# A change to a kernel

A Trainium2 kernel in raw Bass. Each change is traced through the code before it is run; then its result is given, and at the end why.

## The inputs

From the reference program:

~~~python
kernel_name = 'mk_decoder_preln_d1_seqx_r8_6c8fbd'
~~~

The reference program's inputs, by name, type and shape:

~~~text
x: float32 [2, 512, 128]
ctx_1024: float32 [2, 32, 128]
L0_attn_W_qkv: float32 [128, 384]
L0_attn_b_qkv: float32 [384]
L0_attn_W_out: float32 [128, 128]
L0_attn_b_out: float32 [128]
L0_attn_rel_emb_k: float32 [129, 8]
L0_attn_rel_emb_v: float32 [129, 8]
L0_xattn_conv_w: float32 [4, 128, 128]
L0_xattn_conv_b: float32 [128]
L0_ffn_Wq: float32 [128, 128]
L0_ffn_Wk_c: float32 [128, 32]
L0_ffn_Wv_c: float32 [128, 32]
L0_ffn_Wk: float32 [32, 128]
L0_ffn_Wv: float32 [32, 128]
L0_ffn_Wo: float32 [128, 128]
L0_ffn_W_shared_in: float32 [128, 512]
L0_ffn_W_shared_out: float32 [256, 128]
L0_ffn_W1_shared: float32 [128, 512]
L0_ffn_W2_experts: float32 [8, 256, 128]
L0_ffn_Wg_gate: float32 [128, 2]
L0_ffn_We_gate: float32 [128, 8]
L0_ffn_group_bias: float32 [2]
L0_ffn_expert_bias: float32 [8]
L0_ffn_norm1_w: float32 [128]
L0_ffn_norm2_w: float32 [128]
~~~

## The kernel

This version passes the check below. Parts that the changes do not touch are left out, as marked.

~~~python
from contextlib import ExitStack
import concourse.bass as bass
from concourse import mybir
F32 = mybir.dt.float32
BF16 = mybir.dt.bfloat16
ALU = mybir.AluOpType
ACT = mybir.ActivationFunctionType
AX_X = mybir.AxisListType.X
P = 128
B, S, D, H = 2, 512, 128, 16
HD = D // H
NT = B * S // P
IT = S // P
TOK = B * S
R = 64
SLOTS = 6
KR = HD * SLOTS
PR = 64 + KR
Q_PARTS = (0, 1, 2, 0, 0, 1)
K_PARTS = (0, 0, 0, 1, 2, 1)
EXT = 512
ZERO = 255
VW = HD + 1
DC, HID, NE, NG = 32, 256, 8, 2
EPG = NE // NG
LN_EPS, RMS_EPS = 1e-5, 1e-6
Q_SCALE = float(HD) ** -0.5
Q = 64
STEPS = S // Q
CH = 8
BB = 16
XB = (3, 7)
V_ACT = (0, 1, 2, 3)
V_DVE = tuple(q for q in range(4) if q not in V_ACT)
LEAD = 28
SILU_FIRST = 2
HID_FIRST = 3
FIRST_BIAS = 24
HI_AT = 0
M_LEAD = 4
CTX, RATE = 32, 4
CONV = CTX // RATE
C_BQ, C_BK, C_LO, C_HI = range(4)
R_BV, R_LO, R_HI, R_BOUT, R_CONV, R_N1, R_N2 = range(7)
def slots_of(s):
    it, half = divmod(s, 2)
    ja = min(max(it if half else it - 1, 0), IT - 2)
    rest = [j for j in range(IT) if j not in (ja, ja + 1)]
    return [(ja, 0), (ja + 1, 0)] + [(j, 1 if j < ja else 2) for j in rest]
def shared_bank_units():
    units, count = [], {}
    def add(n, kind, args, sem, k=1):
        count[sem] = count.get(sem, 0) + k
        units.append((n, kind, args, sem, count[sem]))
    of_tile = {it: [("s", (IT * b + it, p, e)) if r is None else ("r", (IT * b + it, r, e))
                    for b in range(B) for p, r in [(p, None) for p in range(H // 2)] + [(None, r) for r in range(3)]
                    for e in range(2)] for it in range(IT)}
    plan = [(-1, u) for u in of_tile[0]] + [(-1, ("m", (0,)))]
    for it in range(1, IT):
        first = 0 if it == 1 else 2 * CH * (it - 1) - M_LEAD
        last = 2 * CH * it - M_LEAD
        us = of_tile[it]
        plan += [(first + k * (last - first) // len(us), u) for k, u in enumerate(us)] + [(last, ("m", (it,)))]
    for s_ in range(STEPS):
        plan += [(CH * (s_ + 1) + 2 + 3 * u, ("v", (s_, u))) for u in range(2)]
    for n, (kind, args) in sorted(plan, key=lambda x: x[0]):
        add(n, kind, args, {"s": "m_done", "r": "r_done", "m": "mT_ready", "v": "crel_ready"}[kind], 4 if kind == "v" else 1)
    return units
def build(nc, t):
    with ExitStack() as ctx:
        def sb(name, shape, dt=F32):
            return ctx.enter_context(nc.sbuf_tensor(name, shape, dt))
# ... lines 73 to 75 left out
        q_op = sb("q_op", [P, 2, H // 2, TOK], BF16)
# ... lines 77 to 80 left out
        rel_k = sb("rel_k", [P, EXT], BF16)
        ctxT = sb("ctxT", [P, CH, S])
        p_out = sb("p_out", [P, 2, 4, P])
        crel = sb("crel", [HD, Q, B * H])
        ident = sb("ident", [P, P])
# ... lines 86 to 94 left out
        m_qk = sb("m_qk", [P, NT, H])
        m_rel = sb("m_rel", [P, NT, H])
        neg_m = sb("neg_m", [P, NT, H])
# ... lines 98 to 108 left out
        neg_mT = sb("neg_mT", [H, B * P], BF16)
# ... lines 110 to 113 left out
        w_so = wide[:, 1536:1792].rearrange("p (k o) -> p k o", k=2)
        w_2 = wide[:, 1792:3840].rearrange("p (k n) -> p k n", k=2)
# ... lines 116 to 123 left out
        hid = [arena[:, 2048 * n:2048 + 2048 * n].rearrange("p (k t) -> p k t", k=2) for n in range(2)]
# ... lines 125 to 136 left out
        gsc = arena[:, 8192:9216]
        ps = ctx.enter_context(nc.psum_tensor("ps", [P, 8, 512], F32))
        units = shared_bank_units()
        names = """x_psum ld_x ld_w ld_rel ld_one ln_var ln_std ln_out xT_psum xT_ready
        q_psum k_psum v_psum f_ready cols_ready rows_ready q_split k_split lo_split hi_split lo_ready hi_ready relv_ready v_ready vf_ready
        scr_q scr_k scr_lo scr_hi scr_rel op_q op_k op_lo op_hi rel_zero rel_ready rel_split
        s_psum m_done r_psum r_done negm_ready mT_psum mT_ready m_rows pv_zero
        bias_psum bias_ready st_psum z_ready zexp_done oexp_done pv_done vrel_psum crel_ready
        crel_added ctx_ready ctx_tr ctx_norm cn_psum cn_ready y_psum x_added xb_ready
        ld_wide ld_spare ld_ctx shift_in shift1 shift_done memT_psum memT_ready comp_psum comp_ready
        x2_ready sw_ready lat_psum lat_ready q2_psum k2_psum v2_psum v2_ready rot_done part_ready rope_psum latk_psum latv_psum latk_ready latv_ready
        t_psum t_done n_ready nT_psum nT_ready n_rows n_rows_odd out_ready g_psum g_exp g_pv g_ctx g_nfree
        sq_done rms_var rms_std rms_done gate_psum g_sub g_soft e_sub e_soft gate_done a_psum silu_done hid_ready y3_psum
        y3_done sq2_done dve pool out_done v_one""".split()
        sm = {n: ctx.enter_context(nc.semaphore(n)) for n in names}
        block = ctx.enter_context(nc.Block())
        def row_of(h, b):
            return H * (h % 2) + 2 * (h // 2) + b
        def units_of(n):
            return [(k, *u[1:]) for k, u in enumerate(units) if u[0] == n]
        @block.sync
        def _(sp):
            sp.dma_start(x[:, :, :], t["x"].rearrange("b (t p) d -> p (b t) d", p=P)).then_inc(sm["ld_x"], 16)
            sp.dma_start(ident[:, :], t["ident"]).then_inc(sm["ld_w"], 16)
            sp.dma_start(w_qkv[:, :], t["w_qkv"]).then_inc(sm["ld_w"], 16)
            sp.dma_start(cols[:, 0:4], t["cols"]).then_inc(sm["ld_w"], 16)
# ... lines 163 to 165 left out
            zeros = lambda r, n: bass.AP(t["zeros"].tensor, 0, [[0, r], [1, n]])
            sp.dma_start(k_op[PR:PR + 1, :, :, :].rearrange("o a b c -> o (a b c)"), t["ones"]).then_inc(sm["ld_one"], 16)
            sp.dma_start(k_op[KR:64, :, :, :].rearrange("o a b c -> o (a b c)"), zeros(64 - KR, 3 * (H // 2) * TOK)).then_inc(sm["ld_one"], 16)
            for e, (r0, r1) in enumerate(((KR, PR), (0, 64))):
                sp.dma_start(q_op[r0:r1, e, :, :].rearrange("o b c -> o (b c)"), zeros(r1 - r0, (H // 2) * TOK)).then_inc(sm["ld_one"], 16)
            sp.dma_start(rel_k[:, :], bass.AP(t["zeros"].tensor, 0, [[0, P], [1, EXT]])).then_inc(sm["rel_zero"], 16)
            def write_parts(n, parts, done, val, scr, cols_=slice(0, TOK)):
                sp.wait_ge(sm[done], val)
                sp.dma_start(t["scr"][n][:, :, cols_], parts[:, :, cols_]).then_inc(sm[scr], 16)
            def read_rows(n, dst, scr, val, op, c0=0, w=TOK):
                sp.wait_ge(sm[scr], val)
                for e in range(2):
                    src = bass.AP(t["scr"].tensor, n * P * SLOTS * TOK + e * KR * TOK + c0,
                                  [[TOK, KR], [2 * KR * TOK, H // 2], [1, w]])
                    sp.dma_start((dst[64 * e:64 * e + KR, e] if op == "op_q" else dst[64 * e:64 * e + KR])[:, :, c0:c0 + w], src).then_inc(sm[op], 16)
            wq = lambda b: write_parts(0, parts_q, "q_split", b + 1, "scr_q", slice(b * S, b * S + S))
            wk = lambda b: write_parts(1, parts_k, "k_split", b + 1, "scr_k", slice(b * S, b * S + S))
# ... lines 183 to 195 left out
            for u in range(2):
                sp.dma_start(rel_k[64 * u:64 * u + KR, :],
                             t["scr_rel"].rearrange("d s n -> (d s) n")).then_inc(sm["rel_ready"], 16)
            rk(1)
            write_parts(3, parts_hi, "hi_split", 1, "scr_hi")
            sp.dma_start(rel_v[:, :], bass.AP(t["relv_ext"].tensor, 0, [[HD, P], [1, 384 * HD]])
                         ).then_inc(sm["relv_ready"], 16)
            read_rows(3, k_op[:, 2], "scr_hi", 16, "op_hi")
            write_parts(2, parts_lo, "lo_split", 1, "scr_lo")
            read_rows(2, k_op[:, 1], "scr_lo", 16, "op_lo")
            for it in range(IT):
                sp.wait_ge(sm["mT_ready"], it + 1)
                for e in range(2):
                    dst = q_op[PR:PR + 1, e, :, :].rearrange("o p (b t) -> o p b t", b=B)[:, :, :, it * P:it * P + P]
                    sp.dma_start(dst, neg_mT[8 * e:8 * e + 8, :].rearrange("p (b t) -> p b t", b=B)).then_inc(sm["m_rows"], 16)
            sp.wait_ge(sm["st_psum"], 2 * STEPS * CH)
            sp.dma_start(w_conv, t["w_conv"].rearrange("r i o -> i r o")).then_inc(sm["ld_wide"], 16)
            sp.dma_start(w_in[0], t["w_sin"]).then_inc(sm["ld_wide"], 16)
            sp.dma_start(w_in[1], t["w_1"]).then_inc(sm["ld_wide"], 16)
            sp.dma_start(w_so, t["w_so"].rearrange("(k i) o -> i k o", i=P)).then_inc(sm["ld_wide"], 16)
            for k in range(2):
                sp.dma_start(w_2[:, k, :].rearrange("p (e o) -> p e o", e=NE),
                             t["w_2"].rearrange("e (k i) o -> k i e o", i=P)[k]).then_inc(sm["ld_wide"], 16)
            for dst, name in ((cos, "cos"), (sin, "sin"), (w_q, "w_q"), (w_o, "w_o"), (w_kc, "w_kc"), (w_vc, "w_vc"),
                              (w_k, "w_k"), (w_v, "w_v"), (w_gate[:, 0:NG], "w_gg"), (w_gate[:, NG:], "w_ge")):
                sp.dma_start(dst, t[name]).then_inc(sm["ld_spare"], 16)
            for dst, name, n in ((b_gate[:, 0:NG], "b_gg", NG), (b_gate[:, NG:], "b_ge", NE), (tri, "tri", 16)):
                sp.dma_start(dst, bass.AP(t[name].tensor, 0, [[0, P], [1, n]])).then_inc(sm["ld_spare"], 16)
            sp.wait_ge(sm["ctx_tr"], NT)
            sp.dma_start(shifted[P - CTX:P, 3:NT:4, :], t["ctx"].rearrange("b t d -> t b d")).then_inc(sm["shift_in"], 16)
# ... lines 226 to 232 left out
            for b in range(B):
                sp.dma_start(shifted[P - CONV:P, IT * b + 1, :], comp[CONV * b:CONV * b + CONV, :]).then_inc(sm["shift_in"], 16)
            for b in range(B):
                bs = slice(b * S, b * S + S)
# ... lines 237 to 240 left out
            for n in range(B * 4):
                b, g = divmod(n, 4)
                sp.wait_ge(sm["nT_ready"], n + 1)
                for e in range(2):
                    sp.dma_start(q_op[PR:PR + 1, e, 2 * g:2 * g + 2, b * S:b * S + S],
                                 nm_T[2 * e:2 * e + 2, n % 2, :]).then_inc(sm["n_rows" if n % 2 == 0 else "n_rows_odd"], 16)
            for tt in range(NT):
                b, it = divmod(tt, IT)
# ... lines 249 to 254 left out
            def link(ins):
                chain[0] += 1
                ins.then_inc(sm["pool"], 1)
                pool.wait_ge(sm["pool"], chain[0])
# ... lines 259 to 303 left out
        def _(act):
            def ln_sqrt(n):
                act.wait_ge(sm["ln_var"], n + 1)
                act.activation(std[:, :], var[:, :], ACT.Sqrt).then_inc(sm["ln_std"], 1)
            def copy_xT(n):
                for c in range(2):
                    act.wait_ge(sm["xT_psum"], NT * n + 4 * c + 4)
                    act.activation(xnT[:, 512 * c:512 * c + 512], ps[:, c, :], ACT.Identity).then_inc(sm["xT_ready"], 1)
            ln_sqrt(0)
            copy_xT(0)
            act.wait_ge(sm["cols_ready"], 1)
            def operand(n, o, src, bias, scale, cs, done):
                act.activation(f32_of[n][:, cs], src, ACT.Identity, bias=bias, scale=scale).then_inc(sm[done], 1)
                act.activation(o[:, 0, cs], src, ACT.Identity, bias=bias, scale=scale).then_inc(sm[done], 1)
            for b in range(B):
                cs = slice(b * S, b * S + S)
# ... lines 320 to 325 left out
            act.wait_ge(sm["v_psum"], 1)
            act.activation(v_f32, ps[:, 0:2, :].rearrange("p a b -> p (a b)"), ACT.Identity).then_inc(sm["vf_ready"], 1)
            operand(2, parts_lo, k_psum, cols[:, 5:6], 1.0, slice(0, TOK), "lo_ready")
            def bias_evac(s, k):
# ... lines 330 to 334 left out
                act.activation(band[:, s % 3, :, col:col + BB],
                               ps[:, 4, :].rearrange("p (i h) -> p h i", i=BB), ACT.Identity).then_inc(sm["bias_ready"], 1)
            last_v = {u[2][0]: k for k, u in enumerate(units) if u[1] == "v"}
            def copy_units(n):
                for k, kind, a, sem, val in units_of(n):
                    if kind == "m":
                        act.wait_ge(sm["x_psum"], k + 1)
                        if a[0] >= 1:
                            act.wait_ge(sm["m_rows"], 32 * a[0])
                        act.activation(neg_mT[:, :], ps[0:H, XB[k % 2], 0:B * P], ACT.Identity).then_inc(sm[sem], 1)
                    if kind == "v" and V_ACT:
                        act.wait_ge(sm["x_psum"], k + 1)
                        s, u = a
                        if s >= 1:
                            act.wait_ge(sm["crel_added"], s)
                        for q in V_ACT:
                            i0 = 16 * q + 8 * u
                            act.activation(crel[:, i0:i0 + 8, :].rearrange("d i h -> d (i h)"), ps[32 * q:32 * q + HD, XB[k % 2], 0:256],
                                           ACT.Identity).then_inc(sm[sem], 1)
            act.wait_ge(sm["hi_split"], 1)
            for k in range(CH):
                bias_evac(0, k)
            copy_units(-1)
            act.wait_ge(sm["scr_hi"], 16)
            act.wait_ge(sm["scr_lo"], 16)
            for n in range(STEPS * CH + 2 * CH):
                s, c = divmod(n, CH)
                g, b = divmod(c, 2)
                if s < STEPS:
                    act.wait_ge(sm["st_psum"], 2 * n + 2)
                    if n >= 2:
                        act.wait_ge(sm["pv_done"], n - 1)
                    act.activation(p_out[:, n % 2, :, :].rearrange("p (a e) c -> p e a c", e=2),
                                   ps[:, (2 * n + 1) % 3, :].rearrange("p (e a c) -> p e a c", e=2, a=2), ACT.Exp
# ... lines 369 to 376 left out
            def copy_ctxn(k, tt):
                act.wait_ge(sm["cn_psum"], NT * k + tt + 1)
                act.activation(xnT[:, tt * P:tt * P + P], ps[:, 2 + tt % 2, 0:P], ACT.Identity).then_inc(sm["cn_ready"], 1)
            def tile_sqrt(n, tt):
                act.wait_ge(sm["ln_var"], 1 + NT * n + tt + 1)
                act.activation(std[:, tt:tt + 1], var[:, tt:tt + 1], ACT.Sqrt).then_inc(sm["ln_std"], 1)
# ... lines 383 to 388 left out
            def rms_sqrt(k, tt):
                act.wait_ge(sm["rms_var"], NT * k + tt + 1)
                act.activation(std[:, tt:tt + 1], var[:, tt:tt + 1], ACT.Sqrt).then_inc(sm["rms_std"], 1)
# ... lines 392 to 401 left out
            def latent(kind, b):
                act.wait_ge(sm["latk_psum" if kind == 0 else "latv_psum"], b + 1)
                act.activation(latT[kind][:, b * S:b * S + S], ps[0:DC, (4, 1)[b], :], ACT.Identity
                               ).then_inc(sm["latk_ready" if kind == 0 else "latv_ready"], 1)
            def first_part(n, b):
                act.wait_ge(sm["rot_done"], 2 * b + n + 1)
                for slot in (0, 3, 4) if n == 0 else (0, 1, 2):
                    act.activation(parts2[n][:, slot, b * S:b * S + S], f32_of[n][:, b * S:b * S + S], ACT.Identity
                                   ).then_inc(sm["part_ready"], 1)
# ... lines 411 to 441 left out
            def silu_of(n):
                act.wait_ge(sm["a_psum"], n + 1)
                if n >= 4:
                    act.wait_ge(sm["hid_ready"], n - 3)
                act.activation(silu[:, n % 4, :], ps[:, 2 * (n % 3), :], ACT.Silu).then_inc(sm["silu_done"], 1)
# ... lines 447 to 463 left out
        def _(dve):
            chain = [0]
            def link(ins):
                chain[0] += 1
                ins.then_inc(sm["dve"], 1)
                dve.wait_ge(sm["dve"], chain[0])
# ... lines 470 to 508 left out
            def take_unit(k, kind, a, sem, val):
                bank = XB[k % 2]
                if kind == "s":
                    tt, p, e = a
                    dve.wait_ge(sm["x_psum"], k + 1)
                    dve.tensor_reduce(m_qk[:, tt, 8 * e + p:8 * e + p + 1], ps[:, bank, :], AX_X, ALU.max).then_inc(sm[sem], 1)
                if kind == "r":
                    tt, r, e = a
                    nh = min(3, H // 2 - 3 * r)
                    dve.wait_ge(sm["x_psum"], k + 1)
                    dve.tensor_reduce(m_rel[:, tt, 8 * e + 3 * r:8 * e + 3 * r + nh],
                                      ps[:, bank, 0:nh * (2 * R + 1)].rearrange("p (h c) -> p h c", h=nh),
                                      AX_X, ALU.max).then_inc(sm[sem], 1)
                if kind == "m":
                    it = a[0]
                    dve.wait_ge(sm["r_done"], 12 * (it + 1))
                    dve.wait_ge(sm["m_done"], 32 * (it + 1))
                    dve.scalar_tensor_tensor(neg_m[:, it:NT:IT, :], m_qk[:, it:NT:IT, :], -1.0, m_rel[:, it:NT:IT, :],
                                             ALU.mult, ALU.subtract).then_inc(sm["negm_ready"], 1)
                if kind == "v" and V_DVE:
                    dve.wait_ge(sm["x_psum"], k + 1)
                    s, u = a
                    if s >= 1:
                        dve.wait_ge(sm["crel_added"], s)
                    for q in V_DVE:
                        i0 = 16 * q + 8 * u
                        dve.tensor_copy(crel[:, i0:i0 + 8, :].rearrange("d i h -> d (i h)"), ps[32 * q:32 * q + HD, bank, 0:256]
                                        ).then_inc(sm[sem], 1)
            def ctx_evac(s):
                dve.wait_ge(sm["crel_added"], s + 1)
                if s == 0:
                    dve.wait_ge(sm["lo_split"], 1)
                dve.tensor_copy(ctxT[:, :, Q * s:Q * s + Q], ps[:, 5 + s % 2, :].rearrange("p (c i) -> p c i", i=Q)
                                ).then_inc(sm["ctx_ready"], 1)
            for u in units_of(-1):
                if u[0] == HI_AT:
                    dve.wait_ge(sm["hi_ready"], 2)
                    split_rest(f32_of[3], parts_hi, slot_of(K_PARTS), rest_dve, "hi_split")
                    dve.wait_ge(sm["lo_ready"], 2)
                    dve.memset(ps[:, 5:7, :], 0.0).then_inc(sm["pv_zero"], 1)
                take_unit(*u)
            for n in range(STEPS * CH + 2 * CH):
                s, c = divmod(n, CH)
                g, b = divmod(c, 2)
                if c == 1 and s >= 2:
                    ctx_evac(s - 2)
                us = units_of(n)
                if s < STEPS:
                    dve.wait_ge(sm["st_psum"], 2 * n + 1)
                    if c in (0, 4):
                        dve.wait_ge(sm["bias_ready"], CH * (s + 1))
                    z = band[:, s % 3, :, :].rearrange("p (e k b) c -> p e k b c", e=2, b=B)[:, :, 2 * g:2 * g + 2, b, :]
                    dve.tensor_tensor(z, ps[:, 2 * n % 3, :].rearrange("p (e a c) -> p e a c", e=2, a=2), z, ALU.add
# ... lines 562 to 564 left out
            def ln_stats(tt):
                link(dve.bn_stats(stats[:, tt, :], x[:, tt, :]))
                link(dve.bn_aggr(mv[:, tt, :], stats[:, tt, :]))
                dve.tensor_scalar(var[:, tt:tt + 1], mv[:, tt, 1:2], LN_EPS, None, ALU.add).then_inc(sm["ln_var"], 1)
            def ln_norm(n, tt):
                dve.wait_ge(sm["ln_std"], 1 + NT * n + tt + 1)
                link(dve.reciprocal(rstd[:, tt:tt + 1], std[:, tt:tt + 1]))
                dve.tensor_scalar(xn[:, tt, :], x[:, tt, :], mv[:, tt, 0:1], rstd[:, tt:tt + 1],
                                  ALU.subtract, ALU.mult).then_inc(sm["ln_out"], 1)
            def rms_var(k, tt):
                dve.wait_ge(sm["sq_done"], NT * k + tt + 1)
                dve.tensor_scalar(var[:, tt:tt + 1], mv[:, tt, k:k + 1], 1.0 / D, RMS_EPS, ALU.mult, ALU.add).then_inc(sm["rms_var"], 1)
            def rms_out(k, tt):
                dve.wait_ge(sm["rms_std"], NT * k + tt + 1)
                link(dve.reciprocal(rstd[:, tt:tt + 1], std[:, tt:tt + 1]))
                dst, gain, done = ((xn, R_N1, "ln_out"), (shifted, R_N2, "rms_done"))[k]
                dve.scalar_tensor_tensor(dst[:, tt, :], xn[:, tt, :], rstd[:, tt:tt + 1], rows[:, gain, :], ALU.mult, ALU.mult
                                         ).then_inc(sm[done], 1)
            def attn_finish(k, dst, resid, later):
                for tt in range(NT + max(later)):
                    if tt < NT:
                        dve.wait_ge(sm["ctx_tr"], NT * k + tt + 1)
                        src = ps[:, tt % 2, :].rearrange("p (h r) -> p h r", r=32)
                        link(dve.reciprocal(rsum[:, tt % 2, :], src[:, :, HD]))
                        rs = rsum[:, tt % 2, :]
                        dve.tensor_tensor(dst[:, tt, :].rearrange("p (h d) -> p h d", d=HD), src[:, :, 0:HD],
                                          bass.AP(rs.tensor, rs.offset, [[2 * H, P], [1, H], [0, HD]]), ALU.mult
                                          ).then_inc(sm["ctx_norm"], 1)
                    if tt == 0 and k == 0:
                        dve.wait_ge(sm["xb_ready"], 1)
                    if 3 <= tt < NT + 3:
                        dve.wait_ge(sm["y_psum"], NT * k + tt - 2)
                        dve.tensor_tensor(resid[:, tt - 3, :], ps[:, 4 + (tt - 3) % 2, 0:P], resid[:, tt - 3, :], ALU.add
                                          ).then_inc(sm["x_added"], 1)
                    for lag, step in sorted(later.items()):
                        if 0 <= tt - lag < NT:
                            step(tt - lag)
            def after_add(tt):
                dve.wait_ge(sm["x_added"], tt + 1)
                ln_stats(tt)
# ... lines 605 to 644 left out
            for j in range(-LEAD, 128 + 10):
                su = j + LEAD
                if su < 128:
# ... lines 648 to 653 left out
                    if k == 15:
                        dve.wait_ge(sm["t_done"], 16 * m + 16)
                        dve.tensor_scalar(neg_m[:, IT * b:IT * b + IT, 4 * g:4 * g + 4], m_qk[:, IT * b:IT * b + IT, 4 * g:4 * g + 4],
                                          -1.0, None, ALU.mult).then_inc(sm["n_ready"], 1)
                if j >= 21 and (j - 21) % 16 == 0:
                    n = (j - 21) // 16
                    b, g = divmod(n, 4)
                    dve.wait_ge(sm["g_pv"], 4 * n + 4)
                    dve.tensor_copy(ctxT[:, 2 * g + b, :], ps[:, 6, :]).then_inc(sm["g_ctx"], 1)
            attn_finish(1, ctxn, xn, {5: lambda u: rms_var(0, u), 6: lambda u: rms_out(0, u)})
            def cut(a, n, w=1):
                v = gsc[:, a:a + NT * n * w]
                return v.rearrange("p (t n) -> p t n", n=n) if w == 1 else v.rearrange("p (t n w) -> p t n w", n=n, w=w)
            def spread(v, n):
                return bass.AP(v.tensor, v.offset, [v.ap[0], v.ap[1], [0, n]])
            def hidden(n):
                c, w, k = n // 4, (n // 2) % 2, n % 2
                dve.wait_ge(sm["silu_done"], n + 1)
                dve.tensor_tensor(hid[w][:, k, c * 512:c * 512 + 512], ps[:, 2 * (n % 3) + 1, :], silu[:, n % 4, :], ALU.mult
                                  ).then_inc(sm["hid_ready"], 1)
            for n in range(SILU_FIRST):
                hidden(n)
# ... lines 676 to 715 left out
            dve.tensor_tensor(gate[:, :, 0:4], keep, spread(first, 4), ALU.mult)
            link(dve.tensor_tensor(gate[:, :, 4:8], keep, spread(second, 4), ALU.mult))
            for n in range(HID_FIRST, 8):
                hidden(n)
            def combine(tt):
                dve.wait_ge(sm["y3_psum"], tt + 1)
                b0 = 3 * (tt % 2)
                expert = lambda e: ps[:, b0 + e // 4, (e % 4) * D:(e % 4) * D + D]
                acc, acc2 = xn[:, tt, :], odd_sum[:, tt % 2, :]
                def link2(ins):
                    chain[0] += 1
                    ins.then_inc(sm["dve"], 1)
                    dve.wait_ge(sm["dve"], chain[0] - 1)
                link2(dve.tensor_tensor(acc, ps[:, b0 + 2, 0:D], acc, ALU.add))
                link2(dve.tensor_scalar(acc2, expert(1), gate[:, tt, 1:2], None, ALU.mult))
                for e in (0, 3, 2, 5, 4, 7):
                    a = acc2 if e % 2 else acc
                    link2(dve.scalar_tensor_tensor(a, expert(e), gate[:, tt, e:e + 1], a, ALU.mult, ALU.add))
                link(dve.scalar_tensor_tensor(acc, expert(6), gate[:, tt, 6:7], acc, ALU.mult, ALU.add))
                dve.tensor_tensor(acc, acc, acc2, ALU.add).then_inc(sm["y3_done"], 1)
            for tt in range(NT + 1):
                if tt < NT:
# ... lines 738 to 743 left out
        def _(pe):
            def transpose_x(n):
                for tt in range(NT):
                    pe.wait_ge(sm["ln_out"], NT * n + tt + 1)
                    pe.transpose(ps[:, tt // 4, (tt % 4) * P:(tt % 4) * P + P], xn[:, tt, :], ident[:, :]).then_inc(sm["xT_psum"], 1)
            pe.wait_ge(sm["ld_w"], 80)
            transpose_x(0)
# ... lines 751 to 759 left out
            def fill_unit(k, kind, a, sem, val):
                bank = XB[k % 2]
                if k >= 2:
                    pe.wait_ge(sm[units[k - 2][3]], units[k - 2][4])
                if kind == "s":
                    tt, p, e = a
                    b = tt // IT
                    i = pe.matmul(ps[:, bank, :], q_op[0:PR, e, p, tt * P:tt * P + P], k_op[0:PR, 0, p, b * S:b * S + S], start=True, stop=True)
                if kind == "r":
                    tt, r, e = a
                    for j, p in enumerate(range(3 * r, min(3 * r + 3, H // 2))):
                        i = pe.matmul(ps[:, bank, j * (2 * R + 1):(j + 1) * (2 * R + 1)],
                                      q_op[0:PR, e, p, tt * P:tt * P + P], rel_k[0:PR, ZERO - R:ZERO + R + 1], start=True, stop=True)
                if kind == "m":
                    pe.wait_ge(sm["negm_ready"], a[0] + 1)
                    for b in range(B):
                        i = pe.transpose(ps[0:H, bank, b * P:b * P + P], neg_m[:, IT * b + a[0], :], ident[:, :])
                if kind == "v":
                    s, u = a
                    if u == 0:
                        pe.wait_ge(sm["zexp_done"], CH * (s + 1))
                    for ii in range(8):
                        for slot in range(2):
                            jt = slots_of(s)[slot][0]
                            for q in range(4):
                                qi = 16 * q + 8 * u + ii
                                w = P * jt - (Q * s + qi) + ZERO
                                i = pe.matmul(ps[32 * q:32 * q + HD, bank, B * H * ii:B * H * (ii + 1)], rel_v[:, w * HD:(w + 1) * HD],
                                              band[:, s % 3, :, slot * Q + qi], start=(slot == 0), stop=(slot == 1), skip_group_check=True)
                i.then_inc(sm["x_psum"], 1)
            def bias_block(s, k):
                n, jt = CH * s + k, slots_of(s)[k // 4][0]
                if n >= 1:
                    pe.wait_ge(sm["bias_ready"], n)
                for ii in range(BB):
                    i = Q * s + BB * (k % 4) + ii
                    w = P * jt - i + ZERO
                    mm = pe.matmul(ps[:, 4, B * H * ii:B * H * (ii + 1)], rel_k[0:PR, w:w + P], q_flat[0:PR, :, i], start=True, stop=True)
                mm.then_inc(sm["bias_psum"], 1)
            def scores(m):
                n, other = divmod(m, 2)
                s, c = divmod(n, CH)
                g, b = divmod(c, 2)
                if m >= 3:
                    if other:
                        pe.wait_ge(sm["z_ready"], n)
                    else:
                        pe.wait_ge(sm["oexp_done"], n - 1)
                for k, (jt, v) in enumerate(slots_of(s)[2 * other:2 * other + 2]):
                    for e in range(2):
                        for a in range(2):
                            col = 2 * P * e + P * a + Q * k
                            i = pe.matmul(ps[:, m % 3, col:col + Q],
                                          k_op[0:PR + 1, v, 2 * g + a, b * S + jt * P:b * S + jt * P + P],
                                          q_op[0:PR + 1, e, 2 * g + a, b * S + Q * s:b * S + Q * s + Q],
                                          start=True, stop=True)
                i.then_inc(sm["st_psum"], 1)
            def products(n):
                s, c = divmod(n, CH)
                g, b = divmod(c, 2)
                pe.wait_ge(sm["oexp_done"], n + 1)
                pe.wait_ge(sm["zexp_done"], n + 1)
                if c == 0 and s >= 2:
                    pe.wait_ge(sm["ctx_ready"], s - 1)
                for slot, (jt, v) in enumerate(slots_of(s)):
                    for hh in range(4):
                        h = 4 * g + hh
                        if slot < 2:
                            rhs = band[:, s % 3, row_of(h, b), slot * Q:slot * Q + Q]
                        else:
                            rhs = p_out[:, n % 2, hh, (slot - 2) * Q:(slot - 1) * Q]
                        i = pe.matmul(ps[32 * hh:32 * hh + VW, 5 + s % 2, Q * c:Q * c + Q],
                                      v_sb[:, v, IT * b + jt, h * VW:h * VW + VW], rhs,
                                      start=(c == 0 and slot == 0), stop=False, skip_group_check=True)
                i.then_inc(sm["pv_done"], 1)
            def add_crel(s):
                pe.wait_ge(sm["crel_ready"], 8 * (s + 1))
                for c in range(CH):
                    g, b = divmod(c, 2)
                    for hh in range(4):
                        i = pe.matmul(ps[32 * hh:32 * hh + HD, 5 + s % 2, Q * c:Q * c + Q], ident[0:HD, 0:HD],
                                      crel[:, :, row_of(4 * g + hh, b)], start=False, stop=True, skip_group_check=True)
                i.then_inc(sm["crel_added"], 1)
            pe.wait_ge(sm["f_ready"], 8)
            pe.wait_ge(sm["ld_one"], 64)
            first = units_of(-1)
            for k, u in enumerate(first):
                if k == 0 or (u[1] == "s" and u[2][0] == IT and first[k - 1][2][0] == 0):
                    b = 1 if k else 0
                    pe.wait_ge(sm["op_q"], 32 * (b + 1))
                    pe.wait_ge(sm["op_k"], 32 * (b + 1))
                if u[1] == "r":
                    pe.wait_ge(sm["rel_ready"], 32)
                if k >= FIRST_BIAS and (k - FIRST_BIAS) % 2 == 0 and (k - FIRST_BIAS) // 2 < CH:
                    if k == FIRST_BIAS:
                        pe.wait_ge(sm["hi_ready"], 2)
                        pe.wait_ge(sm["lo_ready"], 2)
                    bias_block(0, (k - FIRST_BIAS) // 2)
                fill_unit(*u)
            for name, val in (("pv_zero", 1), ("m_rows", 32), ("ld_one", 64), ("v_ready", 3), ("op_hi", 32)):
                pe.wait_ge(sm[name], val)
            scores(0)
            scores(1)
            for n in range(STEPS * CH + 2 * CH):
                s, c = divmod(n, CH)
                us = units_of(n)
                nxt = n + 1 if n + 1 < STEPS * CH else None
                if nxt and nxt % (2 * CH) == 0:
                    pe.wait_ge(sm["m_rows"], 32 * (nxt // (2 * CH) + 1))
                if nxt == 3 * CH:
                    pe.wait_ge(sm["op_lo"], 32)
                if nxt == 1:
                    pe.wait_ge(sm["relv_ready"], 16)
                if nxt:
                    scores(2 * nxt)
# ... lines 875 to 890 left out
            def attn_finish(k, src, w):
                for tt in range(NT + 2):
                    b, it = divmod(tt, IT)
                    if tt < NT:
                        if tt >= 2:
                            pe.wait_ge(sm["ctx_norm"], NT * k + tt - 1)
                        for g in range(4):
                            i = pe.transpose(ps[:, tt % 2, g * P:g * P + P], ctxT[:, 2 * g + b, it * P:it * P + P], ident[:, :])
                        i.then_inc(sm["ctx_tr"], 1)
                    if 1 <= tt <= NT:
                        u = tt - 1
                        pe.wait_ge(sm["ctx_norm"], NT * k + u + 1)
                        if u >= 2:
                            pe.wait_ge(sm["cn_ready"], NT * k + u - 1)
                        pe.transpose(ps[:, 2 + u % 2, 0:P], src[:, u, :], ident[:, :]).then_inc(sm["cn_psum"], 1)
                    if tt >= 2:
                        u = tt - 2
                        pe.wait_ge(sm["cn_ready"], NT * k + u + 1)
                        if u >= 2:
                            pe.wait_ge(sm["x_added"], NT * k + u - 1)
                        pe.matmul(ps[:, 4 + u % 2, 0:P], xnT[:, u * P:u * P + P], w, start=True, stop=True).then_inc(sm["y_psum"], 1)
            pe.wait_ge(sm["ctx_ready"], STEPS)
            attn_finish(0, ctxn0, w_out[:, :])
            pe.wait_ge(sm["ln_out"], NT + IT + 3)
            for b in range(B):
                i = pe.transpose(ps[:, 0, CTX * b:CTX * b + CTX], xn[0:CTX, IT * b + 2, :], ident[0:CTX, 0:CTX])
# ... lines 917 to 922 left out
            for tt in range(NT):
                pe.wait_ge(sm["ln_out"], NT * 2 + tt + 1)
                pe.transpose(ps[:, tt // 4, (tt % 4) * P:(tt % 4) * P + P], xn[:, tt, :], ident[:, :]).then_inc(sm["xT_psum"], 1)
            def project(bank, w, rhs, b, done=None):
                i = pe.matmul(ps[0:w.shape[1], bank, :], w, rhs[:, b * S:b * S + S], start=True, stop=True)
                if done:
                    i.then_inc(sm[done], 1)
# ... lines 930 to 954 left out
            for j in range(-LEAD, 128 + 8):
# ... lines 956 to 989 left out
                if 0 <= k < 32 and half < 2:
# ... lines 991 to 1000 left out
                    if half:
                        i.then_inc(sm["g_pv"], 1)
            pe.wait_ge(sm["g_ctx"], 8)
            attn_finish(1, ctxn, w_o)
            def mlp(n):
                c, w, k = n // 4, (n // 2) % 2, n % 2
                if n >= 3:
                    pe.wait_ge(sm["hid_ready"], n - 2)
                for z in range(2):
                    i = pe.matmul(ps[:, 2 * (n % 3) + z, :], w_in[w][:, HID * z + P * k:HID * z + P * k + P], xnT[:, c * 512:c * 512 + 512],
                                  start=True, stop=True)
                i.then_inc(sm["a_psum"], 1)
            def transpose_again(tt):
                pe.wait_ge(sm["ln_out"], NT * 3 + tt + 1)
                pe.transpose(ps[:, 6 + tt // 4, (tt % 4) * P:(tt % 4) * P + P], xn[:, tt, :], ident[:, :]).then_inc(sm["xT_psum"], 1)
            def gate_logits(tt):
                i = pe.matmul(ps[:, 6, 10 * tt:10 * tt + 10], xnT[:, tt * P:tt * P + P], w_gate, start=True, stop=True)
                if tt == NT - 1:
                    i.then_inc(sm["gate_psum"], 1)
# ... lines 1020 to 1028 left out
            pe.wait_ge(sm["xT_ready"], 6)
            for tt in range(IT, NT):
                gate_logits(tt)
            for n in range(1, 8):
                mlp(n)
            for tt in range(NT):
                b0 = 3 * (tt % 2)
                if tt == 0:
                    pe.wait_ge(sm["hid_ready"], 8)
                if tt >= 2:
                    pe.wait_ge(sm["y3_done"], tt - 1)
                for c in range(2):
                    for k in range(2):
                        pe.matmul(ps[:, b0 + c, :], hid[1][:, k, tt * P:tt * P + P], w_2[:, k, c * 512:c * 512 + 512],
                                  start=(k == 0), stop=(k == 1))
                for k in range(2):
                    i = pe.matmul(ps[:, b0 + 2, 0:D], hid[0][:, k, tt * P:tt * P + P], w_so[:, k, :], start=(k == 0), stop=(k == 1))
                i.then_inc(sm["y3_psum"], 1)
def kernel(**inputs):
    import numpy as np
    import concourse.bacc as bacc
    from concourse.bass_utils import run_bass_kernel_spmd
    a = {k: np.ascontiguousarray(v) for k, v in inputs.items()}
    off = np.clip(np.arange(EXT) - ZERO, -R, R) + R
    relk, relv = a["L0_attn_rel_emb_k"], a["L0_attn_rel_emb_v"]
    bqkv = a["L0_attn_b_qkv"]
    import ml_dtypes
    freq = (np.float32(1.0) / np.float32(10000.0) ** (np.arange(0, HD, 2, dtype=np.float32) / np.float32(HD))).astype(np.float32)
    angle = np.tile(np.repeat(freq, 2), H)[:, None] * np.arange(S, dtype=np.float32)[None, :]
    arrays = {
        "x": a["x"],
        "w_qkv": a["L0_attn_W_qkv"],
        "w_out": a["L0_attn_W_out"],
        "ident": np.eye(P, dtype=np.float32),
        "zeros": np.zeros((1, 3 * (H // 2) * TOK), ml_dtypes.bfloat16),
        "ones": np.ones((1, 3 * (H // 2) * TOK), ml_dtypes.bfloat16),
        "cols": np.ascontiguousarray(np.stack([bqkv[:D], bqkv[D:2 * D], np.tile(relk[0], H), np.tile(relk[2 * R], H)], 1)),
        "rows": np.ascontiguousarray(np.stack([bqkv[2 * D:], np.tile(relv[0], H), np.tile(relv[2 * R], H), a["L0_attn_b_out"],
                          a["L0_xattn_conv_b"], a["L0_ffn_norm1_w"], a["L0_ffn_norm2_w"]])),
        "relk_ext": np.ascontiguousarray(relk[off].T),
        "relv_ext": relv[off],
        "ctx": a["ctx_1024"],
        "w_conv": a["L0_xattn_conv_w"],
        "w_q": a["L0_ffn_Wq"], "w_kc": a["L0_ffn_Wk_c"], "w_vc": a["L0_ffn_Wv_c"],
        "w_k": a["L0_ffn_Wk"], "w_v": a["L0_ffn_Wv"], "w_o": a["L0_ffn_Wo"],
        "w_sin": a["L0_ffn_W_shared_in"], "w_so": a["L0_ffn_W_shared_out"],
        "w_1": a["L0_ffn_W1_shared"], "w_2": a["L0_ffn_W2_experts"],
        "w_gg": a["L0_ffn_Wg_gate"], "w_ge": a["L0_ffn_We_gate"],
        "b_gg": a["L0_ffn_group_bias"], "b_ge": a["L0_ffn_expert_bias"],
        "cos": np.ascontiguousarray(np.cos(angle)), "sin": np.ascontiguousarray(np.sin(angle)),
        "tri": np.tril(np.ones((EPG, EPG), np.float32), -1).reshape(-1),
    }
    nc = bacc.Bacc("TRN2", target_bir_lowering=False, num_devices=1)
    t = {n: nc.dram_tensor("in_" + n, v.shape, mybir.dt.from_np(v.dtype), kind="ExternalInput").ap() for n, v in arrays.items()}
    t["scr"] = nc.dram_tensor("scr", (4, P, SLOTS, TOK), BF16, kind="Internal").ap()
    t["scr_rel"] = nc.dram_tensor("scr_rel", (HD, SLOTS, EXT), BF16, kind="Internal").ap()
    t["out"] = nc.dram_tensor("out", (B, S, D), F32, kind="ExternalOutput").ap()
    build(nc, t)
    r = run_bass_kernel_spmd(nc, [{"in_" + n: v for n, v in arrays.items()}], core_ids=[0])
    return r.results[0]["out"]
~~~

## The check

Each version is built for the chip and then run in the instruction-level simulator with its race detector on. The run must end, and the outputs must be finite and agree with the reference within bounds. A version can fail by a data race, a semaphore race, a deadlock, NaN or inf, wrong values, a read of memory that it has not written, or a refusal by the build. The simulator fills memory that was never written with NaN and refuses most reads of bytes that still belong to an earlier tile.

## Change 1, to the kernel above

~~~diff
--- before.py
+++ after.py
@@ -29,15 +29,17 @@
 STEPS = S // Q
 CH = 8
 BB = 16
+Y_BANKS = ((4, 5, 6), (0, 1, 7))
 XB = (3, 7)
 V_ACT = (0, 1, 2, 3)
 V_DVE = tuple(q for q in range(4) if q not in V_ACT)
 LEAD = 28
-SILU_FIRST = 2
+SILU_FIRST = 1
 HID_FIRST = 3
-FIRST_BIAS = 24
+FIRST_BIAS = 6
 HI_AT = 0
-M_LEAD = 4
+M_EARLY, M_RATE = 8, 5
+M_FIRST, M_LEAD, M_END = 3, 1, 2
 CTX, RATE = 32, 4
 CONV = CTX // RATE
 C_BQ, C_BK, C_LO, C_HI = range(4)
@@ -52,15 +54,22 @@
     def add(n, kind, args, sem, k=1):
         count[sem] = count.get(sem, 0) + k
         units.append((n, kind, args, sem, count[sem]))
-    of_tile = {it: [("s", (IT * b + it, p, e)) if r is None else ("r", (IT * b + it, r, e))
-                    for b in range(B) for p, r in [(p, None) for p in range(H // 2)] + [(None, r) for r in range(3)]
-                    for e in range(2)] for it in range(IT)}
-    plan = [(-1, u) for u in of_tile[0]] + [(-1, ("m", (0,)))]
-    for it in range(1, IT):
-        first = 0 if it == 1 else 2 * CH * (it - 1) - M_LEAD
-        last = 2 * CH * it - M_LEAD
-        us = of_tile[it]
-        plan += [(first + k * (last - first) // len(us), u) for k, u in enumerate(us)] + [(last, ("m", (it,)))]
+    plan, n_m = [], {}
+    for it in range(IT):
+        us = [(kind, (IT * b + it, *a)) for b in range(B)
+              for kind, a in [("s", (p, e)) for p in range(H // 2) for e in range(2)] + [("r", (r, e)) for r in range(3) for e in range(2)]]
+        half = len(us) // 2
+        for k, u in enumerate(us):
+            if it == 0:
+                n = -1 if k < half + M_EARLY else (k - half - M_EARLY) // M_RATE
+            else:
+                first = 2 * CH * (it - 1) - M_LEAD if it > 1 else M_FIRST
+                n = first + k * (2 * CH * it - 1 - M_END - first) // len(us)
+            plan.append((n, u))
+            if k == half - 1:
+                plan.append((n if it == 0 else n + 1, ("m", (it, 0))))
+            if k == len(us) - 1:
+                plan.append((n if it == 0 else n + 1, ("m", (it, 1))))
     for s_ in range(STEPS):
         plan += [(CH * (s_ + 1) + 2 + 3 * u, ("v", (s_, u))) for u in range(2)]
     for n, (kind, args) in sorted(plan, key=lambda x: x[0]):
@@ -140,7 +149,7 @@
         names = """x_psum ld_x ld_w ld_rel ld_one ln_var ln_std ln_out xT_psum xT_ready
         q_psum k_psum v_psum f_ready cols_ready rows_ready q_split k_split lo_split hi_split lo_ready hi_ready relv_ready v_ready vf_ready
         scr_q scr_k scr_lo scr_hi scr_rel op_q op_k op_lo op_hi rel_zero rel_ready rel_split
-        s_psum m_done r_psum r_done negm_ready mT_psum mT_ready m_rows pv_zero
+        s_psum m_done r_psum r_done negm_ready mT_psum mT_ready m_rows0 m_rows1 pv_zero
         bias_psum bias_ready st_psum z_ready zexp_done oexp_done pv_done vrel_psum crel_ready
         crel_added ctx_ready ctx_tr ctx_norm cn_psum cn_ready y_psum x_added xb_ready
         ld_wide ld_spare ld_ctx shift_in shift1 shift_done memT_psum memT_ready comp_psum comp_ready
@@ -152,6 +161,7 @@
         block = ctx.enter_context(nc.Block())
         def row_of(h, b):
             return H * (h % 2) + 2 * (h // 2) + b
+        m_rows = ("m_rows0", "m_rows1")
         def units_of(n):
             return [(k, *u[1:]) for k, u in enumerate(units) if u[0] == n]
         @block.sync
@@ -204,10 +214,11 @@
             write_parts(2, parts_lo, "lo_split", 1, "scr_lo")
             read_rows(2, k_op[:, 1], "scr_lo", 16, "op_lo")
             for it in range(IT):
-                sp.wait_ge(sm["mT_ready"], it + 1)
-                for e in range(2):
-                    dst = q_op[PR:PR + 1, e, :, :].rearrange("o p (b t) -> o p b t", b=B)[:, :, :, it * P:it * P + P]
-                    sp.dma_start(dst, neg_mT[8 * e:8 * e + 8, :].rearrange("p (b t) -> p b t", b=B)).then_inc(sm["m_rows"], 16)
+                for b in range(B):
+                    sp.wait_ge(sm["mT_ready"], B * it + b + 1)
+                    for e in range(2):
+                        sp.dma_start(q_op[PR:PR + 1, e, :, b * S + it * P:b * S + it * P + P],
+                                     neg_mT[8 * e:8 * e + 8, b * P:b * P + P]).then_inc(sm[m_rows[b]], 16)
             sp.wait_ge(sm["st_psum"], 2 * STEPS * CH)
             sp.dma_start(w_conv, t["w_conv"].rearrange("r i o -> i r o")).then_inc(sm["ld_wide"], 16)
             sp.dma_start(w_in[0], t["w_sin"]).then_inc(sm["ld_wide"], 16)
@@ -339,9 +350,10 @@
                 for k, kind, a, sem, val in units_of(n):
                     if kind == "m":
                         act.wait_ge(sm["x_psum"], k + 1)
-                        if a[0] >= 1:
-                            act.wait_ge(sm["m_rows"], 32 * a[0])
-                        act.activation(neg_mT[:, :], ps[0:H, XB[k % 2], 0:B * P], ACT.Identity).then_inc(sm[sem], 1)
+                        it, b = a
+                        if it >= 1:
+                            act.wait_ge(sm[m_rows[b]], 32 * it)
+                        act.activation(neg_mT[:, b * P:b * P + P], ps[0:H, XB[k % 2], 0:P], ACT.Identity).then_inc(sm[sem], 1)
                     if kind == "v" and V_ACT:
                         act.wait_ge(sm["x_psum"], k + 1)
                         s, u = a
@@ -359,7 +371,7 @@
             act.wait_ge(sm["scr_lo"], 16)
             for n in range(STEPS * CH + 2 * CH):
                 s, c = divmod(n, CH)
-                g, b = divmod(c, 2)
+                b, g = divmod(c, CH // B)
                 if s < STEPS:
                     act.wait_ge(sm["st_psum"], 2 * n + 2)
                     if n >= 2:
@@ -520,10 +532,11 @@
                                       ps[:, bank, 0:nh * (2 * R + 1)].rearrange("p (h c) -> p h c", h=nh),
                                       AX_X, ALU.max).then_inc(sm[sem], 1)
                 if kind == "m":
-                    it = a[0]
-                    dve.wait_ge(sm["r_done"], 12 * (it + 1))
-                    dve.wait_ge(sm["m_done"], 32 * (it + 1))
-                    dve.scalar_tensor_tensor(neg_m[:, it:NT:IT, :], m_qk[:, it:NT:IT, :], -1.0, m_rel[:, it:NT:IT, :],
+                    it, b = a
+                    tt = IT * b + it
+                    dve.wait_ge(sm["r_done"], 6 * (B * it + b + 1))
+                    dve.wait_ge(sm["m_done"], 16 * (B * it + b + 1))
+                    dve.scalar_tensor_tensor(neg_m[:, tt, :], m_qk[:, tt, :], -1.0, m_rel[:, tt, :],
                                              ALU.mult, ALU.subtract).then_inc(sm["negm_ready"], 1)
                 if kind == "v" and V_DVE:
                     dve.wait_ge(sm["x_psum"], k + 1)
@@ -549,7 +562,7 @@
                 take_unit(*u)
             for n in range(STEPS * CH + 2 * CH):
                 s, c = divmod(n, CH)
-                g, b = divmod(c, 2)
+                b, g = divmod(c, CH // B)
                 if c == 1 and s >= 2:
                     ctx_evac(s - 2)
                 us = units_of(n)
@@ -659,7 +672,7 @@
                     n = (j - 21) // 16
                     b, g = divmod(n, 4)
                     dve.wait_ge(sm["g_pv"], 4 * n + 4)
-                    dve.tensor_copy(ctxT[:, 2 * g + b, :], ps[:, 6, :]).then_inc(sm["g_ctx"], 1)
+                    dve.tensor_copy(ctxT[:, 4 * b + g, :], ps[:, 6, :]).then_inc(sm["g_ctx"], 1)
             attn_finish(1, ctxn, xn, {5: lambda u: rms_var(0, u), 6: lambda u: rms_out(0, u)})
             def cut(a, n, w=1):
                 v = gsc[:, a:a + NT * n * w]
@@ -719,14 +732,14 @@
                 hidden(n)
             def combine(tt):
                 dve.wait_ge(sm["y3_psum"], tt + 1)
-                b0 = 3 * (tt % 2)
-                expert = lambda e: ps[:, b0 + e // 4, (e % 4) * D:(e % 4) * D + D]
+                banks = Y_BANKS[tt % 2]
+                expert = lambda e: ps[:, banks[e // 4], (e % 4) * D:(e % 4) * D + D]
                 acc, acc2 = xn[:, tt, :], odd_sum[:, tt % 2, :]
                 def link2(ins):
                     chain[0] += 1
                     ins.then_inc(sm["dve"], 1)
                     dve.wait_ge(sm["dve"], chain[0] - 1)
-                link2(dve.tensor_tensor(acc, ps[:, b0 + 2, 0:D], acc, ALU.add))
+                link2(dve.tensor_tensor(acc, ps[:, banks[2], 0:D], acc, ALU.add))
                 link2(dve.tensor_scalar(acc2, expert(1), gate[:, tt, 1:2], None, ALU.mult))
                 for e in (0, 3, 2, 5, 4, 7):
                     a = acc2 if e % 2 else acc
@@ -771,9 +784,9 @@
                         i = pe.matmul(ps[:, bank, j * (2 * R + 1):(j + 1) * (2 * R + 1)],
                                       q_op[0:PR, e, p, tt * P:tt * P + P], rel_k[0:PR, ZERO - R:ZERO + R + 1], start=True, stop=True)
                 if kind == "m":
-                    pe.wait_ge(sm["negm_ready"], a[0] + 1)
-                    for b in range(B):
-                        i = pe.transpose(ps[0:H, bank, b * P:b * P + P], neg_m[:, IT * b + a[0], :], ident[:, :])
+                    it, b = a
+                    pe.wait_ge(sm["negm_ready"], B * it + b + 1)
+                    i = pe.transpose(ps[0:H, bank, 0:P], neg_m[:, IT * b + it, :], ident[:, :])
                 if kind == "v":
                     s, u = a
                     if u == 0:
@@ -799,7 +812,7 @@
             def scores(m):
                 n, other = divmod(m, 2)
                 s, c = divmod(n, CH)
-                g, b = divmod(c, 2)
+                b, g = divmod(c, CH // B)
                 if m >= 3:
                     if other:
                         pe.wait_ge(sm["z_ready"], n)
@@ -816,7 +829,7 @@
                 i.then_inc(sm["st_psum"], 1)
             def products(n):
                 s, c = divmod(n, CH)
-                g, b = divmod(c, 2)
+                b, g = divmod(c, CH // B)
                 pe.wait_ge(sm["oexp_done"], n + 1)
                 pe.wait_ge(sm["zexp_done"], n + 1)
                 if c == 0 and s >= 2:
@@ -835,7 +848,7 @@
             def add_crel(s):
                 pe.wait_ge(sm["crel_ready"], 8 * (s + 1))
                 for c in range(CH):
-                    g, b = divmod(c, 2)
+                    b, g = divmod(c, CH // B)
                     for hh in range(4):
                         i = pe.matmul(ps[32 * hh:32 * hh + HD, 5 + s % 2, Q * c:Q * c + Q], ident[0:HD, 0:HD],
                                       crel[:, :, row_of(4 * g + hh, b)], start=False, stop=True, skip_group_check=True)
@@ -844,19 +857,20 @@
             pe.wait_ge(sm["ld_one"], 64)
             first = units_of(-1)
             for k, u in enumerate(first):
-                if k == 0 or (u[1] == "s" and u[2][0] == IT and first[k - 1][2][0] == 0):
-                    b = 1 if k else 0
+                if u[1] == "s" and u[2][1:] == (0, 0):
+                    b = u[2][0] // IT
                     pe.wait_ge(sm["op_q"], 32 * (b + 1))
                     pe.wait_ge(sm["op_k"], 32 * (b + 1))
                 if u[1] == "r":
                     pe.wait_ge(sm["rel_ready"], 32)
                 if k >= FIRST_BIAS and (k - FIRST_BIAS) % 2 == 0 and (k - FIRST_BIAS) // 2 < CH:
                     if k == FIRST_BIAS:
+                        pe.wait_ge(sm["op_q"], 64)
                         pe.wait_ge(sm["hi_ready"], 2)
                         pe.wait_ge(sm["lo_ready"], 2)
                     bias_block(0, (k - FIRST_BIAS) // 2)
                 fill_unit(*u)
-            for name, val in (("pv_zero", 1), ("m_rows", 32), ("ld_one", 64), ("v_ready", 3), ("op_hi", 32)):
+            for name, val in (("pv_zero", 1), ("m_rows0", 32), ("ld_one", 64), ("v_ready", 3), ("op_hi", 32)):
                 pe.wait_ge(sm[name], val)
             scores(0)
             scores(1)
@@ -864,8 +878,8 @@
                 s, c = divmod(n, CH)
                 us = units_of(n)
                 nxt = n + 1 if n + 1 < STEPS * CH else None
-                if nxt and nxt % (2 * CH) == 0:
-                    pe.wait_ge(sm["m_rows"], 32 * (nxt // (2 * CH) + 1))
+                if nxt and nxt % (2 * CH) in (0, CH // B):
+                    pe.wait_ge(sm[m_rows[nxt % CH // (CH // B)]], 32 * (nxt // (2 * CH) + 1))
                 if nxt == 3 * CH:
                     pe.wait_ge(sm["op_lo"], 32)
                 if nxt == 1:
@@ -895,7 +909,7 @@
                         if tt >= 2:
                             pe.wait_ge(sm["ctx_norm"], NT * k + tt - 1)
                         for g in range(4):
-                            i = pe.transpose(ps[:, tt % 2, g * P:g * P + P], ctxT[:, 2 * g + b, it * P:it * P + P], ident[:, :])
+                            i = pe.transpose(ps[:, tt % 2, g * P:g * P + P], ctxT[:, 4 * b + g, it * P:it * P + P], ident[:, :])
                         i.then_inc(sm["ctx_tr"], 1)
                     if 1 <= tt <= NT:
                         u = tt - 1
@@ -1032,17 +1046,19 @@
             for n in range(1, 8):
                 mlp(n)
             for tt in range(NT):
-                b0 = 3 * (tt % 2)
-                if tt == 0:
+                b0, b1, b2 = Y_BANKS[tt % 2]
+                if tt in (0, 1):
+                    pe.wait_ge(sm["hid_ready"], 6 + tt)
+                if tt == IT:
                     pe.wait_ge(sm["hid_ready"], 8)
                 if tt >= 2:
                     pe.wait_ge(sm["y3_done"], tt - 1)
                 for c in range(2):
                     for k in range(2):
-                        pe.matmul(ps[:, b0 + c, :], hid[1][:, k, tt * P:tt * P + P], w_2[:, k, c * 512:c * 512 + 512],
+                        pe.matmul(ps[:, (b0, b1)[c], :], hid[1][:, k, tt * P:tt * P + P], w_2[:, k, c * 512:c * 512 + 512],
                                   start=(k == 0), stop=(k == 1))
                 for k in range(2):
-                    i = pe.matmul(ps[:, b0 + 2, 0:D], hid[0][:, k, tt * P:tt * P + P], w_so[:, k, :], start=(k == 0), stop=(k == 1))
+                    i = pe.matmul(ps[:, b2, 0:D], hid[0][:, k, tt * P:tt * P + P], w_so[:, k, :], start=(k == 0), stop=(k == 1))
                 i.then_inc(sm["y3_psum"], 1)
 def kernel(**inputs):
     import numpy as np
~~~

### Trace

1. Hunks in order.
- Constants: `Y_BANKS` is added, `SILU_FIRST` goes 2→1, `FIRST_BIAS` 24→6, and the M_* constants are new.
- `shared_bank_units`: the units of a tile go batch by batch, and there is one "m" unit per (it, b).
- Semaphore `m_rows` becomes `m_rows0` and `m_rows1`.
- SP row writes, ACT `neg_mT` copies, DVE `neg_m` and the PE transpose are all split per batch.
- `g, b = divmod(c, 2)` becomes `b, g = divmod(c, CH // B)` on ACT, DVE and PE.
- `ctxT` is indexed `4 * b + g` in the second attention's evacuation and in the transposes.
- Combine banks come from `Y_BANKS`.
- First PE loop: the `op_q`/`op_k` condition changes, and `op_q` 64 is awaited at `FIRST_BIAS`.
- PE main loop: `m_rows` waits at every batch change. Final loop: `hid_ready` waits become 6, 7 and 8.

2. Unit list. One tile has 2×(16 s + 6 r) = 44 units, with half = 22. For it=0, us 0..29 get n=-1. Batch 0 has s at k=0..15 and r at k=16..21, then m(0,0) at k=22. Batch 1's first eight s units are k=23..30. The remaining 14 have n=(k-30)//5, so 0..2, and m(0,1) has n=2. For it=1, first=3: the half ends at 3+210//44=7 with m at 8, and the last is 3+430//44=12 with m at 13. For it=2, first=15 and the last unit is 15+43·14//44=28, m at 29. The stable sort keeps it order, since each tile's units begin after the previous m.

3. Do the DVE counts match? m(it,b) waits `r_done` 6(2it+b+1) and `m_done` 16(2it+b+1). For (0,0) these are 6 and 16; for (0,1), 12 and 32; for (3,1), 48 and 128. The list gives exactly those counts because batches no longer interleave. PE's `negm_ready` 2it+b+1 matches one increment per m.

4. Rows of the maximum. SP waits `mT_ready` 2it+b+1, then two DMAs give `m_rows{b}` 32 per it. ACT waits 32·it before rewriting its own half of `neg_mT`. Each wait demands the full sum of both DMAs, and the next pair cannot be issued before the ACT write, so no partial increments mix. PE: nxt=4 waits `m_rows1` 32, nxt=16 waits `m_rows0` 64, nxt=20 waits `m_rows1` 64. m(0,1) is filled in iteration 2 and nxt=4 is asked in iteration 3; m(1,0) at 8 precedes iteration 15. No cycle appears. Before `scores(0)`, which has b=0, `m_rows0` 32 suffices.

5. Chunk renumbering. For c=5, b=1 and g=1. `scores`, the z view, `products` and `add_crel` agree, and the column block is Q*c. `ctx_evac` copies c into `ctxT[:, c]`, which the transposes read as 4b+g. The second attention writes 4b+g too. The layouts agree.

6. First PE loop, batch operands. k=0 waits for batch 0's operands. Unit k=23 has u[2]=(4,0,0), so b=1 waits 64. Every s unit of batch 1 follows it.

7. Bias blocks now run at k=6, 8, ..., 20. `bias_block(0, 0)` executes `pe.matmul(ps[:, 4, ...], rel_k[0:PR, w:w + P], q_flat[0:PR, :, i], ...)`. Its operands are `q_flat` (both batches, hence the new `op_q` 64) and `rel_k`. Who writes `rel_k`? SP zeroes it with `rel_zero`, then two DMAs fill rows 0:KR and 64:64+KR with `rel_ready` 16 each. At s=0, k=0, jt=0, i=0, w=255, so columns 255..382 are read, over partitions 0..111. Both loads cover part of that area.

8. Which wait orders PE after those DMAs? The printed one is `if u[1] == "r": pe.wait_ge(sm["rel_ready"], 32)`. The first r unit is k=16. Before, the first bias block at 24 came after it. Now the blocks at k=6, 8, 10, 12 and 14 come before it, and the block at 16 just after.

9. Does another awaited semaphore close this? At k=6 PE has waited for `f_ready` 8, `ld_one` 64, `op_k` 32, `op_q` 64, `hi_ready` 2, `lo_ready` 2 and the `m_done` chain. `op_q` is raised by the DMAs into `q_op`, which SP issues before `rel_k`'s DMAs, so it proves nothing about those. `lo_ready` comes from ACT's `operand(2, ...)`, and the printed ACT lines before it wait on nothing from the `rel_k` loads. `m_done` comes from DVE reductions, and the printed DVE lines wait for `hi_ready` and `lo_ready` only. `op_k` 64, from `rk(1)` issued after the `rel_ready` loads, is awaited only at k=23. The left-out PE lines before the loop and SP lines 183-195 are not visible. A `rel_ready` wait there would close the question, but the printed wait stands at the r units. So the read of `rel_k` is unordered with its writing DMAs.

10. Is the same block safe otherwise? Bank 4 is filled by bias blocks, with each next block waiting `bias_ready`. `lo_ready` 2 shows the earlier evacuation of the k projection. ACT does all eight `bias_evac` before `copy_units(-1)`, and PE reaches the block at k=20 before unit 24 waits on `mT_ready`. No deadlock follows. The body of `bias_evac` is partly left out.

11. Final loop. mlp(5) used banks 4 and 5, and `hid_ready` 6 shows them consumed. mlp(6) used 0 and 1, and `hid_ready` 7 shows that. Tiles 0..3 read hid columns of c=0, finished by n=3. Tile 4 waits for 8. Bank 6 held gate logits, read on DVE ahead of the linked gate result and so before hidden(3). Bank 7 held transposes, whose copy was awaited by `xT_ready` 6. Reuse at tt=2 and 3 waits `y3_done` 1 and 2. These bank changes are ordered.

12. `SILU_FIRST`=1: DVE runs hidden(0) before the left-out gate lines. hidden(1) and hidden(2) must be reached through `SILU_FIRST` and `HID_FIRST` in left-out lines, so that is not judged.

13. Weighing. The reordering by batch, the row semaphores and the output banks close. The bias blocks moved ahead of the only printed `rel_ready` wait leave PE reads of `rel_k` against two DMA writes that nothing orders. A race detector would be expected to report this on any schedule, before wrong values are compared. The forecast is a data race on `rel_k`, with the left-out PE lines as the remaining doubt.

Verdict before the run: it fails with a data race (chance of passing: 14 in 100).

### Result

The version failed with a data race.

~~~text
RaceCondition: Single-core race (core 0)
READ(rel_k) without proper synchronization with prior op WRITE(rel_k) that updates rel_ready to 16, but this READ only waited on rel_ready >= 0. The prior op is SDMA packets on HWDGE queue of SP (qSPDynamicHW) engines 0,1,2,3,4,5,6,7,8,9,10,11,12,13,14,15 (#23 on engine 0).
Prior Instruction I-85 :  SP DMACopy wait:S[rel_zero]>=16 out=[dt.bfloat16@rel_k_set:[[512, 48], [1, 512]]] in=[dt.bfloat16@scr_rel_set:[[512, 48], [1, 512]]] queue=qSPDynamicHW mode=Copy oob_is_err=True cce_op=AluOpType.bypass single_packet=False ant_dge_precooked=True  update:S[rel_ready]+=16
Current Instruction I-3090 :  PE Matmult wait:S[lo_ready]>=2 out=[dt.float32@ps_set+2048:[[4096, 128], [1, 32]]] in=[dt.bfloat16@q_op_set:[[16384, 112], [512, 32]], dt.bfloat16@rel_k_set+255:[[512, 112], [1, 128]]] start_tensor_calc=True stop_tensor_calc=True tile_size=(128, 128) tile_position=(0, 0) 
~~~

## Trying a fix

Step 8 found it: PE's bias block at `FIRST_BIAS` = 6, I-3090, reads `rel_k` at column 255 before any r unit waits `rel_ready`; I-85 is SP's load, for which PE has not waited. A repair can supply the full 32 before `bias_block(0, 0)`; the `FIRST_BIAS` branch keeps the early placement.

~~~diff
--- before.py
+++ after.py
@@ -867,4 +867,5 @@
                     if k == FIRST_BIAS:
                         pe.wait_ge(sm["op_q"], 64)
+                        pe.wait_ge(sm["rel_ready"], 32)
                         pe.wait_ge(sm["hi_ready"], 2)
                         pe.wait_ge(sm["lo_ready"], 2)
~~~

The two `rel_k` loads raise `rel_ready` by 16 each, so 32 orders PE behind both, and behind the zero fill on which they wait. Every later bias block inherits that. SP issues the loads before `rk(1)`, and they likely need no product of PE's unit loop, so a deadlock is unlikely. What remains is a second fault hidden by the first, mainly in the left-out lines around `SILU_FIRST` or `band`; the printed counts close. Chance of passing: 85 in 100.

The patched version passed the check.

The run confirms the one added wait; the patched version was not run on a chip. It cures the fault: all eight early bias blocks now follow both loads. PE's units from k=6 to k=15 give up their freedom to run before the loads land, and the wait at the r units becomes redundant. That the loads need nothing from PE's loop was partly a guess at left-out lines, as was the risk named around `SILU_FIRST` and `band`; the pass bears out that no deadlock follows.

## Why change 1 failed

The rule is in the Trainium skill's DMA page: data has landed only once the full semaphore increment has arrived, and waits on the semaphores of DMAs that SP issued earlier do not stand in for this one. The kernel before was protected by position: its first block came at k=24, after the wait at k=16. A chip is exposed too: a matmul there may read zeros or partly landed data. How often it would was not run.

The trace in hindsight. The trace's forecast was right, and steps 7 to 9 decided it. Step 1 calls the M_* constants new, but `M_LEAD` was there before and goes from 4 to 1. Step 3 says that batches "no longer interleave", but `of_tile` already had `for b in range(B)` outermost, so a tile's units went batch by batch before as well; the counts in step 3 hold. Step 1 is also false in "`m_rows` waits at every batch change". The code waits only where `nxt % (2 * CH)` is 0 or 4, while the batch also changes at 8 and 12; step 4's own list is right. Step 9 also says that the printed DVE lines wait for `hi_ready` and `lo_ready` only; `take_unit` waits on `x_psum` too, but PE itself raises that, and it proves nothing about the `rel_k` loads. The result settles step 9's doubt about left-out lines: no `rel_ready` wait stood before the block. Step 10's account of bank 4 after the k projection, step 11's reads of bank 6 by DVE and its copy out of bank 7, and step 12 rest on left-out lines. The patched version keeps `FIRST_BIAS` = 6, the batch order, `SILU_FIRST` = 1 and `Y_BANKS`, and the check found no fault in them.

To carry over. When a constant moves matmuls earlier in a loop whose waits sit under a condition on the unit kind, list every operand of the moved matmul and find the wait on its DMA's full count before the new first position.
